# Overlapping the first two shared blocks of the feed-forward pipeline with the routing prologue: loads, transposes, matmuls and activations moved into the per-chunk loop

A Trainium2 kernel in raw Bass, reviewed for correctness before it was run.

## The reference

~~~python
import numpy as np
import jax
import jax.numpy as jnp
def _softmax(x, axis=-1):
    return jax.nn.softmax(x, axis=axis)
def _gelu(x):
    return jax.nn.gelu(x, approximate=True)
def _silu(x):
    return jax.nn.silu(x)
def _sigmoid(x):
    return jax.nn.sigmoid(x)
def _layernorm(x, axis=-1, eps=1e-05):
    m = jnp.mean(x, axis=axis, keepdims=True)
    v = jnp.var(x, axis=axis, keepdims=True)
    return (x - m) / jnp.sqrt(v + eps)
def _scatter_add(tgt, idx, src, axis=0):
    return tgt.at[idx].add(src)
def _segment_sum(src, seg, n):
    return jax.ops.segment_sum(src, seg, n)
kernel_name = 'mk_macaron_d1_jaxref_r8_ca2da3'
def setup_inputs(seed: int=0):
    np.random.seed(seed)
    _w = jnp.asarray
    def _L0_attn_setup():
        import jax, jax.numpy as jnp
        import numpy as np
        HEADS = 16
        def _split_heads(t, h):
            b, y, hd = t.shape
            d = hd // h
            return t.reshape(b, y, h, d).transpose(0, 2, 1, 3).reshape(b * h, y, d)
        def _merge_heads(t, b, h):
            bh, y, d = t.shape
            return t.reshape(b, h, y, d).transpose(0, 2, 1, 3).reshape(b, y, h * d)
        key = jax.random.key(seed)
        ks = jax.random.split(key, 5)
        B, S, D = (8, 512, 128)
        scale = 1.0 / np.sqrt(D)
        x = jax.random.normal(ks[0], (B, S, D), dtype=jnp.float32)
        Wq = jax.random.normal(ks[1], (D, D), dtype=jnp.float32) * scale
        Wk = jax.random.normal(ks[2], (D, D), dtype=jnp.float32) * scale
        Wv = jax.random.normal(ks[3], (D, D), dtype=jnp.float32) * scale
        Wo = jax.random.normal(ks[4], (D, D), dtype=jnp.float32) * scale
        return {'x': x, 'Wq': Wq, 'Wk': Wk, 'Wv': Wv, 'Wo': Wo}
    _L0_attn_in = _L0_attn_setup()
    def _L0_ffn_setup():
        import jax, jax.numpy as jnp
        import numpy as np
        B, S, DIM = (4, 256, 128)
        E, K, HID = (8, 2, 512)
        key = jax.random.key(seed)
        ks = jax.random.split(key, 8)
        init = lambda k, sh: jax.random.normal(k, sh, jnp.float32) * 0.02
        return {'x': jax.random.normal(ks[0], (B, S, DIM), jnp.float32), 'gate_w': init(ks[1], (DIM, E)), 'gate_b': jnp.zeros((E,), jnp.float32), 'w1': init(ks[2], (E, DIM, HID)), 'b1': jnp.zeros((E, HID), jnp.float32), 'w2': init(ks[3], (E, HID, DIM)), 'b2': jnp.zeros((E, DIM), jnp.float32), 'ws1': init(ks[4], (DIM, HID)), 'bs1': jnp.zeros((HID,), jnp.float32), 'ws2': init(ks[5], (HID, DIM)), 'bs2': jnp.zeros((DIM,), jnp.float32)}
    _L0_ffn_in = _L0_ffn_setup()
    _d = {'L0_attn_x': _L0_attn_in['x'], 'L0_attn_Wq': _L0_attn_in['Wq'], 'L0_attn_Wk': _L0_attn_in['Wk'], 'L0_attn_Wv': _L0_attn_in['Wv'], 'L0_attn_Wo': _L0_attn_in['Wo'], 'L0_ffn_gate_w': _L0_ffn_in['gate_w'], 'L0_ffn_gate_b': _L0_ffn_in['gate_b'], 'L0_ffn_w1': _L0_ffn_in['w1'], 'L0_ffn_b1': _L0_ffn_in['b1'], 'L0_ffn_w2': _L0_ffn_in['w2'], 'L0_ffn_b2': _L0_ffn_in['b2'], 'L0_ffn_ws1': _L0_ffn_in['ws1'], 'L0_ffn_bs1': _L0_ffn_in['bs1'], 'L0_ffn_ws2': _L0_ffn_in['ws2'], 'L0_ffn_bs2': _L0_ffn_in['bs2']}
    _x0 = _d['L0_attn_x']
    _d['L0_attn_x'] = jax.random.normal(jax.random.fold_in(jax.random.key(seed), 1), (32, 256, 128), dtype=_x0.dtype)
    del _x0
    return _d
def reference(L0_attn_x, L0_attn_Wq, L0_attn_Wk, L0_attn_Wv, L0_attn_Wo, L0_ffn_gate_w, L0_ffn_gate_b, L0_ffn_w1, L0_ffn_b1, L0_ffn_w2, L0_ffn_b2, L0_ffn_ws1, L0_ffn_bs1, L0_ffn_ws2, L0_ffn_bs2):
    def _L0_attn_ref(x, Wq, Wk, Wv, Wo):
        import jax, jax.numpy as jnp
        import numpy as np
        HEADS = 16
        def _split_heads(t, h):
            b, y, hd = t.shape
            d = hd // h
            return t.reshape(b, y, h, d).transpose(0, 2, 1, 3).reshape(b * h, y, d)
        def _merge_heads(t, b, h):
            bh, y, d = t.shape
            return t.reshape(b, h, y, d).transpose(0, 2, 1, 3).reshape(b, y, h * d)
        b = x.shape[0]
        h = HEADS
        q = _split_heads(x @ Wq.T, h)
        k = _split_heads(x @ Wk.T, h)
        v = _split_heads(x @ Wv.T, h)
        d = q.shape[-1]
        z = jnp.einsum('byq,byk->bkq', q, k) / jnp.sqrt(jnp.asarray(d, x.dtype))
        z = jax.nn.softmax(z, axis=-1)
        z = jnp.einsum('byz,bvy->bvz', z, v)
        z = _merge_heads(z, b, h)
        return z @ Wo.T
    def _L0_ffn_ref(x, gate_w, gate_b, w1, b1, w2, b2, ws1, bs1, ws2, bs2):
        import jax, jax.numpy as jnp
        import numpy as np
        B, S, DIM = (4, 256, 128)
        E, K, HID = (8, 2, 512)
        orig_shape = x.shape
        xf = x.reshape(-1, DIM)
        logits = xf @ gate_w + gate_b
        top_w, top_i = jax.lax.top_k(logits, K)
        gw = jax.nn.softmax(top_w, axis=-1).astype(xf.dtype)
        combine = (gw[:, :, None] * jax.nn.one_hot(top_i, E, dtype=xf.dtype)).sum(axis=1)
        out = jnp.zeros_like(xf)
        for e in range(E):
            h = jax.nn.gelu(xf @ w1[e] + b1[e], approximate=False)
            out = out + combine[:, e:e + 1] * (h @ w2[e] + b2[e])
        shared = jax.nn.gelu(xf @ ws1 + bs1, approximate=False) @ ws2 + bs2
        return (out + shared).reshape(orig_shape)
    x = L0_attn_x
    x = x + 0.5 * _L0_ffn_ref(_layernorm(x, axis=-1), L0_ffn_gate_w, L0_ffn_gate_b, L0_ffn_w1, L0_ffn_b1, L0_ffn_w2, L0_ffn_b2, L0_ffn_ws1, L0_ffn_bs1, L0_ffn_ws2, L0_ffn_bs2)
    x = x + _L0_attn_ref(_layernorm(x, axis=-1), L0_attn_Wq, L0_attn_Wk, L0_attn_Wv, L0_attn_Wo)
    x = x + 0.5 * _L0_ffn_ref(_layernorm(x, axis=-1), L0_ffn_gate_w, L0_ffn_gate_b, L0_ffn_w1, L0_ffn_b1, L0_ffn_w2, L0_ffn_b2, L0_ffn_ws1, L0_ffn_bs1, L0_ffn_ws2, L0_ffn_bs2)
    return x
_drawn_inputs = setup_inputs
def setup_inputs(seed=0):
    import zlib
    import numpy as np
    out = dict(_drawn_inputs(seed))
    spreads = {'L0_ffn_gate_b': (0.0, 0.1),
     'L0_ffn_b1': (0.0, 0.416),
     'L0_ffn_b2': (0.0, 0.1),
     'L0_ffn_bs1': (0.0, 0.317),
     'L0_ffn_bs2': (0.0, 0.1)}
    factors = {}
    for name, (base, spread) in spreads.items():
        noise = np.random.default_rng([zlib.crc32(name.encode()), seed]).standard_normal(out[name].shape)
        drawn = base * np.exp(spread * noise) if base else spread * noise
        out[name] = jnp.asarray(drawn.astype(out[name].dtype))
    for name, factor in factors.items():
        out[name] = (out[name] * factor).astype(out[name].dtype)
    return out
~~~

## The kernel before

This version passed the check below.

Parts that the change does not touch are left out, as marked.

~~~python
from contextlib import ExitStack
import numpy as np
import concourse.bass as bass
from concourse import mybir
F32 = mybir.dt.float32
BF16 = mybir.dt.bfloat16
I32 = mybir.dt.int32
ALU = mybir.AluOpType
ACT = mybir.ActivationFunctionType
AX = mybir.AxisListType
P = 128
HEAD = 8
EPS = 1e-5
BIG = 3.0e38
TILES = 8
HALF = TILES // 2
SEQS = TILES // 2
CHUNK = TILES * P
BT = 4
BLOCK = BT * P
STEPS = 8
RING = 4
AHEAD = 5
HIGH_ON_ACT = True
FREE = 12
HBANK = [0, 1, 2, 0, 1, 2, 0, 1, 2, 0, 1, 2, 0, 1, 2, 1]
def back(pattern, at):
    n = len(pattern)
    return next(d for d in range(1, n + 1) if pattern[(at - d) % n] == pattern[at % n])
def macaron_block(nc, x, wq, wk, wv, wo, gate_w, gate_b, w1, b1, w2, b2, ws1, bs1, ws2, bs2, out):
    batch, seq, dim = x.shape
    experts, _, hidden = w1.shape
    HC = hidden // P
    NX = experts + 1
    SH = experts
    tokens = batch * seq
    groups = 2
    chunks = tokens // CHUNK
    per_group = chunks // groups
    gtok = tokens // groups
    SHARED = gtok // BLOCK
    ROUTED = (2 * gtok - experts) // BLOCK + experts
    NB = per_group * STEPS
    ROUTED_AT = NB - ROUTED
    RT = ROUTED
    assert dim == P and seq == 2 * P and HC == 4
    assert SHARED <= ROUTED_AT < STEPS + AHEAD
    CAP = gtok + BLOCK
    DUMMY = experts * CAP
    SROW = DUMMY + BLOCK
    NR = SROW + gtok
    NE = 4 * NB + 8
    K2 = 2 * TILES
    E_BASE = float(np.exp(1.0))
    EXP_BASE = float(np.exp(1.0 / np.sqrt(HEAD)))
    with ExitStack() as ctx:
        def sb(name, shape, dt=F32):
            return ctx.enter_context(nc.sbuf_tensor(name, shape, dt))
        def sem(name):
            return ctx.enter_context(nc.semaphore(name))
        def psum(name, shape, dt=F32):
            return ctx.enter_context(nc.psum_tensor(name, shape, dt))
        xbuf = nc.dram_tensor("slots_in", [4 * NR, 2 * P], BF16, kind="Internal").ap()
        ybuf = [nc.dram_tensor(f"slots_out{g}", [NB * BLOCK, P], F32, kind="Internal").ap() for g in range(groups)]
        X = sb("X", [P, chunks * TILES, P])
# ... lines 66 to 197 left out
        x_v = x.rearrange("(c b) (p j) d -> c p b j d", b=SEQS, j=2)
        def norm_count(L, s, which):
            if L < 2:
                return s + L * per_group
# ... lines 202 to 235 left out
        def chunk_of(L, s):
            return s + (L % groups) * per_group
        def parity(L, s):
            return (s + 1) % 2 if L == 0 else 0
        def wait_apart(eng, sem, value):
# ... lines 241 to 243 left out
            return nc.values_load(table[0:1, bass.ds(n, 1)], engines=[eng.engine], min_val=0, max_val=most,
                                  skip_runtime_bounds_check_because="the table is built from counts that bound its values")
        def first_buffer(L):
            return (L * per_group) - 2
        def buffer_free(eng, sems, per_stage, L, s):
            if L == 0:
                if s >= 2:
                    eng.wait_ge(sems[parity(L, s)], per_stage + (0 if parity(L, s) else 16))
            else:
                eng.wait_ge(sems[0], s * per_stage + (first_buffer(L) * per_stage + 16))
        block = ctx.enter_context(nc.Block())
        @block.sync
        def _(sp):
            for t in range(RING):
                sp.sem_inc(y_stored[t], 16)
            sp.sem_inc(shared_stored[0], 16)
            def load_x(c):
                sp.dma_start(X[:, c * TILES:(c + 1) * TILES, :].rearrange("p (b j) d -> p b j d", b=SEQS),
                             x_v[c]).then_inc(xload[c // per_group], 16)
            def load_expert(n):
                e = SH if n == 0 else n - 1
                if n >= 2:
                    sp.wait_ge(w_lo, 2 * (n - 1))
                sp.dma_start(wst[:, n % 2, 0, :], ws1 if e == SH else w1[e]).then_inc(wload[n % 2], 16)
                sp.dma_start(wst[:, n % 2, 1, :].rearrange("p (j d) -> p j d", j=HC),
                             (ws2 if e == SH else w2[e]).rearrange("(j p) d -> p j d", p=P)).then_inc(wload[n % 2], 16)
            def store_shared(L, s):
                wait_apart(sp, split_lo, s + (L * per_group + 1))
                row = s * CHUNK + ((L * NR) + SROW)
                sp.dma_start(xbuf[bass.ds(row, CHUNK), :].rearrange("(p t) d -> p t d", t=TILES),
                             xhl[:, parity(L, s), :, :]).then_inc(shared_stored[parity(L, s)], 16)
            def load_block(n, slot):
                if not isinstance(n, int) or n >= RING:
                    wait_apart(sp, turned, n + (FREE - RING + 1))
                row = look_up(sp, rtab, n, 4 * NR - BLOCK)
                sp.dma_start(xin[:, slot, :, :], xbuf[bass.ds(row, BLOCK), :].rearrange("(p j) d -> p j d", j=BT))\
                    .then_inc(block_in[slot], 16)
            def store_block(L, s, u):
                n = s * STEPS + ((L - 1) * NB + u)
                wait_apart(sp, y_ready, n + (1 + FREE))
                row = s * (STEPS * BLOCK) + u * BLOCK
                sp.dma_start(ybuf[(L - 1) % groups][bass.ds(row, BLOCK), :].rearrange("(p j) d -> p j d", j=BT),
                             yout[:, u % RING, :, :]).then_inc(y_stored[u % RING], 16)
            def pad_slots(L):
                sp.wait_ge(table_ready, L + 1)
# ... lines 289 to 293 left out
            def fetch_shared(L, s):
                wait_apart(sp, combined, s + ((L - 2) * per_group + FREE))
                sp.dma_start(ysh[:, :, :], ybuf[L % groups][bass.ds(s * CHUNK, CHUNK), :].rearrange("(p t) d -> p t d", t=TILES))\
                    .then_inc(shared_back, 16)
            def store_chunk(L, s):
                c = chunk_of(L, s)
                wait_apart(sp, combined, s + ((L - 2) * per_group + FREE + 1))
                for b in range(SEQS):
                    src = X[:, bass.ds(c * TILES + 2 * b, 2), :]
                    dst = out[bass.ds(c * SEQS + b, 1)].rearrange("a (p j) d -> (a p) j d", j=2)
                    sp.dma_start(dst, src).then_inc(stored, 16)
            for c in range(per_group):
                load_x(c)
                if c == 0:
# ... lines 308 to 310 left out
                    sp.dma_start(gb[:, :], gate_b.rearrange("(a e) -> a e", a=1).to_broadcast([P, experts])).then_inc(aload, 16)
                    sp.dma_start(b1row[0:experts * HC, :], b1.rearrange("e (j p) -> (e j) p", p=P)).then_inc(aload, 16)
                    sp.dma_start(b1row[experts * HC:NX * HC, :], bs1.rearrange("(j p) -> j p", p=P)).then_inc(aload, 16)
                    sp.dma_start(b2row[0:experts, :], b2).then_inc(aload, 16)
                    sp.dma_start(b2row[experts:NX, :], bs2.rearrange("(a d) -> a d", a=1)).then_inc(aload, 16)
            load_expert(0)
            load_expert(1)
            for c in range(per_group, chunks):
                load_x(c)
            sp.wait_ge(const_ready, 1)
            for g in range(1, 4):
                sp.dma_start(xbuf[g * NR + DUMMY:g * NR + DUMMY + BLOCK, :].rearrange("(p j) d -> p j d", j=BT),
                             zero[:, :, :]).then_inc(zero_ready, 16)
            for s in range(per_group):
                store_shared(0, s)
                load_expert(2 * s + 2) if 2 * s + 2 < NX else None
                load_expert(2 * s + 3) if 2 * s + 3 < NX else None
            sp.wait_ge(zero_ready, 48)
            sp.wait_ge(scattered[0], 16)
            for i in range(2):
                sp.wait_ge(shared_stored[i], 32 + (0 if i else 16))
            sp.wait_ge(scattered[1], 2 * 16 * K2)
            sp.wait_ge(const_ready, 2)
            sp.sem_inc(turned, FREE)
            for n in range(AHEAD):
                load_block(n, n % RING)
            def blocks_and_chunks(L, s):
                first = isinstance(s, int)
                if L < 4:
                    wait_apart(sp, shared_stored[0], s * 16 + (16 * (first_buffer(L) + 1)))
                if L >= 2 and not first:
                    fetch_shared(L, s)
                for u in range(STEPS):
                    n = s * STEPS + ((L - 1) * NB + u)
                    if L >= 2 and first and u == 1:
                        for t in range(RING):
                            sp.wait_ge(y_stored[t], 16 * (NB // RING * (L - 1) + 1 + (t < u)))
                        fetch_shared(L, s)
                    if u + AHEAD == ROUTED_AT:
                        if L == 1:
                            wait_apart(sp, scattered[0], s * (16 * K2) + (16 * K2 * first_buffer(L) + 16))
                        elif first:
                            pad_slots(L - 1)
                            sp.wait_ge(scattered[0], 16 * K2 * first_buffer(L) + 16)
                    load_block(n + AHEAD, (u + AHEAD) % RING)
                    store_block(L, s, u)
# ... lines 357 to 363 left out
            for t in range(RING):
                sp.wait_ge(y_stored[t], 16 * (NB // RING * 4 + 1))
            with sp.Fori(0, per_group) as s:
                fetch_shared(5, s)
                store_chunk(5, s)
            sp.wait_ge(stored, 16 * SEQS * chunks)
            for t in range(RING):
                sp.wait_ge(y_stored[t], 16 * (NB // RING * 4 + 1))
            for t in range(RING):
                sp.wait_ge(block_in[t], 16 * (NB // RING * 4 + 1 + (t < AHEAD - RING)))
        @block.gpsimd
        def _(pool):
            pool.memset(zero[:, :, :], 0.0).then_inc(const_ready, 1)
            order = [0]
            def put(inst):
# ... lines 379 to 409 left out
            pool.affine_select(out=mk, in_=mk, compare_op=ALU.is_ge, fill=0.0, base=HEAD - 1,
                               pattern=[[HEAD, P // HEAD], [0, HEAD]], channel_multiplier=-1).then_inc(const_ready, 1)
            pool.dma_start(xbuf[DUMMY:DUMMY + BLOCK, :].rearrange("(p j) d -> p j d", j=BT), zero[:, :, :]).then_inc(scattered[0], 16)
            pool.sem_inc(combined, FREE)
            def root(n):
                pool.wait_ge(var_ready, n + 1)
                pool.tensor_tensor(rstd[:, :], ve[:, :], mhalf[:, :], ALU.pow).then_inc(rstd_ready, 1)
# ... lines 417 to 419 left out
            def head_exp(t):
                pool.wait_ge(hd_ready, t + 1)
                pool.tensor_tensor(hex_[:, :, :], expbase[:, :].rearrange("p (b i) -> p b i", b=SEQS), hd2[:, :, :], ALU.pow)\
                    .then_inc(exp_ready, 1)
            def scatter(r, par, rows=range(K2)):
                if rows[0] == 0:
                    pool.wait_ge(split_lo, r + 1)
                    wait_apart(pool, idx_ready, r + 1)
                for a in rows:
                    pool.indirect_dma_start(xbuf[:, :], bass.IndirectOffsetOnAxis(idx[:, par, a:a + 1], 0),
                                            xhl[:, par, a % TILES, :], None).then_inc(scattered[par], 16)
            def gather(L, s, par=0, rows=range(K2)):
                k = s + (L - 2) * per_group
                c = chunk_of(L, s)
                if rows[0] == 0:
                    pool.wait_ge(combined, k + (FREE - (1 if L == 5 and s > 0 else 0)))
                    pool.tensor_copy(gidx[:, par, :], gix[:, bass.ds(c, 1), :].rearrange("p a k -> p (a k)"))\
                        .then_inc(gidx_ready, 1)
                    wait_apart(pool, gidx_ready, k + 1)
                for a in rows:
                    pool.indirect_dma_start(yg[:, par, a, :], None, ybuf[L % groups][:, :],
                                            bass.IndirectOffsetOnAxis(gidx[:, par, a:a + 1], 0)).then_inc(gathered[par], 16)
            for s in range(per_group):
                root(norm_count(0, s, 1))
                if s > 0:
                    scatter(s - 1, parity(0, s - 1))
                gate_exp(s)
            with pool.Fori(0, per_group) as s:
                root(norm_count(1, s, 1))
                scatter(s + (per_group - 1), 0)
                gate_exp(s + per_group)
            def part(a, b):
                return range(a * K2 // 8, b * K2 // 8)
            def outputs_stored(L):
                pool.wait_ge(table_ready, L - 1)
                for t in range(RING):
                    pool.wait_ge(y_stored[t], 16 * (NB // RING * (L - 1) + 1))
            for L in range(2, 4):
                outputs_stored(L)
                gather(L, 0)
                if L > 2:
                    gate_exp(L * per_group - 1)
                scatter(L * per_group - 1, 0, part(0, 3))
# ... lines 463 to 467 left out
                gather(L, 1, 0, part(1, 8))
                def rest(s, last):
                    r = s + (L * per_group - 1)
                    gate_exp(r)
# ... lines 472 to 490 left out
            for s in range(per_group):
                gather(5, s, s % 2)
            pool.wait_ge(scattered[0], 16 + 16 * K2 * first_buffer(4))
        @block.tensor
        def _(pe):
            pe.wait_ge(aload, 160)
            pe.wait_ge(const_ready, 2)
            for n, m in enumerate((0, 1, 3)):
                pe.transpose(c0[:, n, :], watt[:, m, :], idf[:, :])
            pe.transpose(c0[:, 3, 0:NX * HC], b1row[:, :], idf[0:NX * HC, 0:NX * HC])
            pe.transpose(c0[:, 3, NX * HC:NX * HC + NX], b2row[:, :], idf[0:NX, 0:NX]).then_inc(wT_ready, 1)
            pe.wait_ge(wT_sb, 5)
            def turn_half(n, h, bank=None):
                pe.wait_ge(xn_ready, n + 1)
                if h == 1 and bank is None:
                    pe.wait_ge(xnT_ready, n * 2 + 1)
                for t in range(HALF):
                    last = pe.transpose((bank or c0)[:, t, :], xn[:, h * HALF + t, :], idf[:, :])
                last.then_inc(xn_turned, 1)
            def turn_both(n):
                turn_half(n, 0)
                turn_half(n, 1, c1)
            def gate(n, r):
                pe.wait_ge(xnT_ready, n * 2 + 2)
                for t in range(TILES):
                    last = pe.matmul(c1[:, 0, t * experts:(t + 1) * experts], xnT[:, t * P:(t + 1) * P], gw[:, :],
                                     start=True, stop=True)
                last.then_inc(gate_done, 1)
            def rank(r):
                pe.wait_ge(assign_ready, r + 1)
# ... lines 521 to 523 left out
                for t in range(1, TILES):
                    last = pe.matmul(o[:, t:, :], onesb[:, :], assign[:, 0:TILES - t, :], start=False, stop=t == TILES - 1)
                last.then_inc(rank_done, 1)
            def count(L):
                pe.wait_ge(sums_ready, L + 1)
                pe.matmul(c1[:, 0, 0:experts], onesb[:, :], asum[:, :], start=True, stop=True).then_inc(count_done, 1)
            def att_gram(n, t):
                pe.wait_ge(xn_ready, n + 1)
                for b in range(SEQS):
                    for j in range(2):
                        v = xn[:, 2 * b + j, :]
                        last = pe.matmul(c1[:, b, :], v, v, start=j == 0, stop=j == 1)
                last.then_inc(gram_done, 1)
            def att_product(ready, t, lhsT, rhs, done):
                pe.wait_ge(ready, t + 1)
                for b in range(SEQS):
                    last = pe.matmul(c1[:, b, :], lhsT[:, b, :], rhs, start=True, stop=True)
                last.then_inc(done, 1)
            def att_out(n, t):
                pe.wait_ge(weff_sb, t + 1)
                pe.wait_ge(xnT_ready, n * 2 + 2)
                for h, bank in enumerate((c0, c1)):
                    for a in range(HALF):
                        tile = h * HALF + a
                        last = pe.matmul(bank[:, a, :], xnT[:, tile * P:(tile + 1) * P], weff[:, tile // 2, :],
                                         start=True, stop=True)
                    last.then_inc(att_done, 1)
            def turn_block(n, slot, landed):
                pe.wait_ge(block_in[slot], landed)
                pe.wait_ge(xT_ready, n + FREE)
                for h in range(2):
                    for j in range(BT):
                        last = pe.transpose(tps[:, h, j, :], xin[:, slot, j, h * P:(h + 1) * P], idb[:, :])
                last.then_inc(turned, 1)
            def up(n, u, e):
                slot = u % RING
                pe.wait_ge(xT_ready, n + FREE + 1)
                for j in range(HC):
                    at = HC * slot + j
                    bank = hps[HBANK[at]]
                    pe.wait_ge(gelu_done, n * HC + (j + 1 - back(HBANK, at) + FREE))
                    wh = w1h[:, bass.ds(e, 1), j * P:(j + 1) * P].rearrange("p a d -> p (a d)")
                    wl = w1l[:, bass.ds(e, 1), j * P:(j + 1) * P].rearrange("p a d -> p (a d)")
                    pe.matmul(bank[:, :], wh, xT[:, slot, 0, :], start=True, stop=False)
                    pe.matmul(bank[:, :], wh, xT[:, slot, 1, :], start=False, stop=False)
                    pe.matmul(bank[:, :], wl, xT[:, slot, 0, :], start=False, stop=True).then_inc(up_done, 1)
            def turn_y(n, u):
                pe.wait_ge(yT_ready, n + (1 + FREE))
                pe.wait_ge(y_ready, n + FREE)
                for t in range(BT):
                    last = pe.transpose(yps[:, t, :], yT[:, u % 2, t * P:(t + 1) * P], idf[:, :])
                last.then_inc(y_turned, 1)
            def down(n, u, e):
                g = u % 2
                pe.wait_ge(yT_ready, n + FREE)
                for j in range(HC):
                    if j == 0:
                        pe.wait_ge(hi0_done, n + 1)
                        pe.wait_ge(lo_done, n * 2 + 1)
                    if j == HC // 2:
                        pe.wait_ge(lo_done, n * 2 + 2)
                    wh = w2h[:, bass.ds(e, 1), j * P:(j + 1) * P].rearrange("p a d -> p (a d)")
                    wl = w2l[:, bass.ds(e, 1), j * P:(j + 1) * P].rearrange("p a d -> p (a d)")
                    pe.matmul(ytps[:, :], wh, gh[:, g, j, :], start=j == 0, stop=False)
                    pe.matmul(ytps[:, :], wh, gl[:, g, j, :], start=False, stop=False)
                    last = pe.matmul(ytps[:, :], wl, gh[:, g, j, :], start=False, stop=j == HC - 1)
                last.then_inc(down_done, 1)
            pe.sem_inc(down_done, FREE)
            for s in range(per_group):
                n1 = norm_count(0, s, 1)
                turn_both(n1)
                gate(n1, s)
                rank(s)
            count(0)
            pe.wait_ge(w_lo, 2 * NX)
            turn_block(0, 0, 16)
            turn_block(1, 1, 16)
            up(0, 0, SH)
            turn_block(2, 2, 16)
            up(1, 1, SH)
            down(0, 0, SH)
            def blocks_and_chunks(L, s):
                first = isinstance(s, int)
                n0 = norm_count(L, s, 0)
                n1 = norm_count(L, s, 1)
                t_ = s + (L - 2) * per_group
                Lt, st = tail_of(L, s)
                pieces = place(L, s, [
                    ("rank", lambda: rank(st + Lt * per_group)),
                    ("count", lambda: count(L - 1)),
                    ("gram", lambda: att_gram(n0, t_)),
                    ("turn0a", lambda: turn_half(n0, 0)),
                    ("ga", lambda: att_product(gram_sb, t_, gram, wkT[:, :], a_done)),
                    ("turn0b", lambda: turn_half(n0, 1)),
                    ("scores", lambda: att_product(a_sb, t_, gA, wqT[:, :], scores_done)),
                    ("ct", lambda: att_product(prob_ready, t_, prob, watt[:, 2, :], ct_done)),
# ... lines 620 to 641 left out
        def _(act):
            act.wait_ge(wT_ready, 1)
            for n, m in enumerate((wqT, wkT, woT)):
                act.activation(m[:, :], c0[:, n, :], ACT.Copy).then_inc(wT_sb, 1)
            act.activation(b1t[:, :], c0[:, 3, 0:NX * HC], ACT.Copy).then_inc(wT_sb, 1)
            act.activation(b2t[:, :], c0[:, 3, NX * HC:NX * HC + NX], ACT.Copy).then_inc(wT_sb, 1)
            def weights_high(n):
                e = SH if n == 0 else n - 1
# ... lines 650 to 652 left out
            def split_high(L, s):
                act.wait_ge(xn_ready, norm_count(L, s, 1) + 1)
                buffer_free(act, scattered, 16 * K2, L, s)
                buffer_free(act, shared_stored, 16, L, s)
                act.activation(xhl[:, parity(L, s), :, 0:P], xn[:, :, :], ACT.Copy).then_inc(split_hi, 1)
            def take_xnT(n, h, bank=None):
                act.wait_ge(xn_turned, n * 2 + (h + 2))
                act.activation(xnT[:, h * HALF * P:(h + 1) * HALF * P], (bank or c0)[:, :, :].rearrange("p t d -> p (t d)"), ACT.Copy)\
                    .then_inc(xnT_ready, 1)
            def take(done, t, dst, kept):
                act.wait_ge(done, t + 1)
                act.activation(dst[:, :, :], c1[:, :, :], ACT.Copy).then_inc(kept, 1)
            def gelus(n, u, js, e):
                slot = u % RING
                for j in js:
                    act.wait_ge(up_done, n * HC + (j + 1))
                    if j == 0:
                        act.wait_ge(down_done, n + (FREE - 1))
                    act.activation(g32[:, u % 2, j, :], hps[HBANK[HC * slot + j]][:, :], ACT.Gelu,
                                   bias=b1t[:, bass.ds(e * HC + j, 1)]).then_inc(gelu_done, 1)
            def high(n, u, half):
                act.wait_ge(gelu_done, n * HC + (2 * half + 2 + FREE))
                act.activation(gh[:, u % 2, 2 * half:2 * half + 2, :], g32[:, u % 2, 2 * half:2 * half + 2, :], ACT.Copy)\
                    .then_inc((hi0_done, hi1_done)[half], 1)
            def take_yT(n, u, e):
                act.wait_ge(down_done, n + (1 + FREE))
                act.wait_ge(y_turned, n + (FREE - 1))
                act.activation(yT[:, u % 2, :], ytps[:, :], ACT.Identity, bias=b2t[:, bass.ds(e, 1)]).then_inc(yT_ready, 1)
            def take_y(n, u, stored_before):
                act.wait_ge(y_turned, n + (1 + FREE))
                act.wait_ge(y_stored[u % RING], stored_before)
                act.activation(yout[:, u % RING, :, :], yps[:, :, :], ACT.Copy).then_inc(y_ready, 1)
            act.sem_inc(xn_turned, 1)
            act.sem_inc(gelu_done, FREE)
            act.sem_inc(y_ready, FREE)
            act.sem_inc(yT_ready, FREE)
            act.sem_inc(y_turned, FREE)
            weights_high(0)
            for s in range(per_group):
                split_high(0, s)
                take_xnT(norm_count(0, s, 1), 0)
                take_xnT(norm_count(0, s, 1), 1, c1)
                weights_high(2 * s + 1)
                weights_high(2 * s + 2)
            act.wait_ge(const_ready, 2)
            for n in range(2):
                gelus(n, n, (0, 1), SH)
                high(n, n, 0)
                gelus(n, n, (2, 3), SH)
                if HIGH_ON_ACT:
                    high(n, n, 1)
            take_yT(0, 0, SH)
            def blocks_and_chunks(L, s):
                first = isinstance(s, int)
                n0 = norm_count(L, s, 0)
                n1 = norm_count(L, s, 1)
                t_ = s + (L - 2) * per_group
                pieces = place(L, s, [
                    ("gram", lambda: take(gram_done, t_, gram, gram_sb)),
                    ("turn0a", lambda: take_xnT(n0, 0)),
                    ("ga", lambda: take(a_done, t_, gA, a_sb)),
                    ("turn0b", lambda: take_xnT(n0, 1)),
                    ("ct", lambda: take(ct_done, t_, cT, ct_sb)),
                    ("weff", lambda: take(weff_done, t_, weff, weff_sb)),
                    ("turn1", lambda: (take_xnT(n1, 0), take_xnT(n1, 1, c1))),
                    ("split", lambda: split_high(L, s))])
                e_next = look_up(act, etab, s * STEPS + ((L - 1) * NB + 1), SH)
                for u in range(STEPS):
                    n = s * STEPS + ((L - 1) * NB + u)
                    if u == ROUTED_AT - 2 and first:
                        act.wait_ge(table_ready, L)
                    e_down, e_next = e_next, look_up(act, etab, n + 2, SH)
                    gelus(n + 2, u + 2, (0, 1), e_next)
                    high(n + 2, u + 2, 0)
                    gelus(n + 2, u + 2, (2, 3), e_next)
                    if HIGH_ON_ACT:
                        high(n + 2, u + 2, 1)
                    for piece in pieces[2 * u]:
                        piece()
                    take_y(n, u, s * (16 * STEPS // RING) + 16 * ((L - 1) * NB // RING + u // RING + 1))
                    take_yT(n + 1, u + 1, e_down)
                    for piece in pieces[2 * u + 1]:
                        piece()
            act.wait_ge(table_ready, 1)
            for L in range(1, 5):
                iterations(act, L, blocks_and_chunks)
        @block.vector
        def _(dve):
            class Order:
                base, n = 0, 0
            def step(inst):
                Order.n += 1
                inst.then_inc(dve_order, 1)
            def settle():
                dve.wait_ge(dve_order, Order.base + Order.n)
            def weights_low(n):
                e = SH if n == 0 else n - 1
                dve.wait_ge(w_hi, 2 * n + 2)
                dve.tensor_tensor(w1l[:, e, :], wst[:, n % 2, 0, :], w1h[:, e, :], ALU.subtract).then_inc(w_lo, 1)
                dve.tensor_tensor(w2l[:, e, :], wst[:, n % 2, 1, :], w2h[:, e, :], ALU.subtract).then_inc(w_lo, 1)
            def tile_of(c, t):
                return X[:, bass.ds(c * TILES + t, 1), :].rearrange("p a d -> p (a d)")
            def stats(c, n):
                for t in range(TILES):
                    step(dve.bn_stats(st6[:, t, :], tile_of(c, t)))
                wait_apart(dve, dve_order, Order.base + Order.n)
                for t in range(TILES):
                    step(dve.bn_aggr(mv[:, t, :], st6[:, t, :]))
                settle()
                dve.tensor_scalar(ve[:, :], mv[:, :, 1], EPS, None, ALU.add).then_inc(var_ready, 1)
            def normalise(c, n):
                dve.wait_ge(rstd_ready, n + 1)
                dve.wait_ge(xn_turned, n * 2 + 1)
                for t in range(TILES):
                    last = dve.tensor_scalar(xn[:, t, :], tile_of(c, t),
                                             mv[:, t, 0:1], rstd[:, t:t + 1], ALU.subtract, ALU.mult)
                last.then_inc(xn_ready, 1)
            def split_low(L, s):
                par = parity(L, s)
# ... lines 772 to 827 left out
            TAIL_STEPS = 12 + 5 + 4
            ROUTE_STEPS = 2 * TILES + TAIL_STEPS
            COMBINE_STEPS = 2 * TILES
            ATT_STEPS = 2 * TILES + 6 + 2
# ... lines 832 to 879 left out
            TABLE_STEPS = 24
            def note_sums():
                settle()
                dve.tensor_copy(arow[:, 0:1], asum[:, 0:1]).then_inc(sums_ready, 1)
            def combine_choice(L, s, ch, par=0, times=None):
                k = s + (L - 2) * per_group
                c = chunk_of(L, s)
                if ch == 0:
                    dve.wait_ge(gathered[par], (k + 1 if times is None else times) * (16 * K2))
                else:
                    settle()
# ... lines 891 to 894 left out
            def combine_shared(L, s):
# ... lines 896 to 899 left out
                dve.scalar_tensor_tensor(xa, ysh[:, :, :], 0.5, xa, ALU.mult, ALU.add).then_inc(combined, 1)
                wait_apart(dve, combined, k + (1 + FREE))
            def att_soft1(t):
                dve.wait_ge(scores_done, t + 1)
# ... lines 904 to 911 left out
            def att_soft2(t):
# ... lines 913 to 919 left out
                for b in range(SEQS):
                    last = dve.tensor_tensor(prob[:, b, :].rearrange("p (k i) -> p k i", i=HEAD),
                                             mask[:, :].rearrange("p (k i) -> p k i", i=HEAD),
                                             hp[:, b, :].unsqueeze(1).to_broadcast([P, P // HEAD, HEAD]), ALU.mult)
                last.then_inc(prob_ready, 1)
            def att_add(L, s, t):
                c = chunk_of(L, s)
                for h, bank in enumerate((c0, c1)):
                    dve.wait_ge(att_done, t * 2 + (h + 1))
                    xa = X[:, bass.ds(c * TILES + h * HALF, HALF), :]
                    dve.tensor_tensor(xa, bank[:, :, :], xa, ALU.add).then_inc(att_added, 1)
                wait_apart(dve, att_added, t * 2 + 2)
            ATT_STEPS -= 2
            def take_xT(n, u):
                dve.wait_ge(turned, n + (1 + FREE))
                dve.tensor_copy(xT[:, u % RING, :, :].rearrange("p h s -> p (h s)"),
                                tps[:, :, :, :].rearrange("p h a b -> p (h a b)")).then_inc(xT_ready, 1)
            def split_block(n, u):
                g = u % 2
                dve.wait_ge(hi0_done, n + 1)
                dve.tensor_tensor(gl[:, g, 0:2, :], g32[:, g, 0:2, :], gh[:, g, 0:2, :], ALU.subtract).then_inc(lo_done, 1)
                if not HIGH_ON_ACT:
                    dve.wait_ge(gelu_done, n * HC + (4 + FREE))
                    dve.tensor_copy(gh[:, g, 2:4, :], g32[:, g, 2:4, :]).then_inc(hi1_done, 1)
                dve.wait_ge(hi1_done, n + 1)
                dve.tensor_tensor(gl[:, g, 2:4, :], g32[:, g, 2:4, :], gh[:, g, 2:4, :], ALU.subtract).then_inc(lo_done, 1)
            dve.sem_inc(xT_ready, FREE)
            dve.wait_ge(const_ready, 2)
            dve.wait_ge(aload, 160)
            dve.wait_ge(xload[0], 16 * per_group)
            total = 0
            for s in range(per_group):
                Order.base, Order.n = total, 0
                n1 = norm_count(0, s, 1)
                stats(s, n1)
                if s == 0:
                    weights_low(0)
                normalise(s, n1)
                split_low(0, s)
                weights_low(2 * s + 1)
                route(0, s)
                weights_low(2 * s + 2)
                slots(0, s)
                weights(0, s)
                assert Order.n == ROUTE_STEPS, Order.n
                total += ROUTE_STEPS
            Order.base, Order.n = total, 0
            note_sums()
            table(0)
            assert Order.n == TABLE_STEPS, Order.n
            total += TABLE_STEPS
            for n in range(2):
                take_xT(n, n)
            split_block(0, 0)
            take_xT(2, 2)
            split_block(1, 1)
            dve.wait_ge(xload[1], 16 * per_group)
            def blocks_and_chunks(L, s):
                n0 = norm_count(L, s, 0)
                n1 = norm_count(L, s, 1)
                t_ = s + (L - 2) * per_group
                c = chunk_of(L, s)
                tail = tail_of(L, s)
                pieces = place(L, s, [
                    ("route", lambda: route(*tail)),
                    ("slots", lambda: slots(*tail)),
                    ("weights", lambda: weights(*tail)),
                    ("combine0", lambda: combine_choice(L, s, 0)),
                    ("combine1", lambda: combine_choice(L, s, 1)),
                    ("combine2", lambda: combine_shared(L, s)),
                    ("stats0", lambda: stats(c, n0)),
# ... lines 991 to 1007 left out
            CHUNK_STEPS = {1: ROUTE_STEPS, 2: ROUTE_STEPS + COMBINE_STEPS + ATT_STEPS,
                           3: ROUTE_STEPS + COMBINE_STEPS + ATT_STEPS, 4: COMBINE_STEPS}
            FIRST_STEPS = {2: ROUTE_STEPS - TAIL_STEPS + COMBINE_STEPS + ATT_STEPS + TABLE_STEPS,
# ... lines 1011 to 1031 left out
_INS = ['L0_attn_x', 'L0_attn_Wq', 'L0_attn_Wk', 'L0_attn_Wv', 'L0_attn_Wo', 'L0_ffn_gate_w', 'L0_ffn_gate_b',
        'L0_ffn_w1', 'L0_ffn_b1', 'L0_ffn_w2', 'L0_ffn_b2', 'L0_ffn_ws1', 'L0_ffn_bs1', 'L0_ffn_ws2', 'L0_ffn_bs2']
def kernel(**inputs):
# ... lines 1035 to 1040 left out
    for name in _INS:
        a = _np.ascontiguousarray(inputs[name])
        arrays[f"in_{name}_dram"] = a
        args.append(nc.dram_tensor(f"in_{name}_dram", a.shape, _mybir.dt.from_np(a.dtype), kind="ExternalInput").ap())
    shape = arrays["in_L0_attn_x_dram"].shape
    args.append(nc.dram_tensor("out_0_dram", shape, _mybir.dt.float32, kind="ExternalOutput").ap())
# ... lines 1047 to 1050 left out
~~~

## The change

The prologue used to normalise and route all four chunks of the first group before the block pipeline began. The change starts the pipeline inside that loop. Blocks 0 to 3 are loaded once the first two chunks are stored; block 0 is turned and put through its up matmuls at the end of the third chunk, and block 1's up and block 0's down run inside the fourth. The statistics of the next chunk also move ahead of the routing weights of the current one, and the `HIGH_ON_ACT` switch is removed.

~~~diff
--- before.py
+++ after.py
@@ -20,9 +20,8 @@
 BLOCK = BT * P
 STEPS = 8
 RING = 4
 AHEAD = 5
-HIGH_ON_ACT = True
 FREE = 12
 HBANK = [0, 1, 2, 0, 1, 2, 0, 1, 2, 0, 1, 2, 0, 1, 2, 1]
 def back(pattern, at):
     n = len(pattern)
@@ -255,8 +254,9 @@
         @block.sync
         def _(sp):
             for t in range(RING):
                 sp.sem_inc(y_stored[t], 16)
+            sp.sem_inc(turned, FREE)
             sp.sem_inc(shared_stored[0], 16)
             def load_x(c):
                 sp.dma_start(X[:, c * TILES:(c + 1) * TILES, :].rearrange("p (b j) d -> p b j d", b=SEQS),
                              x_v[c]).then_inc(xload[c // per_group], 16)
@@ -322,18 +322,23 @@
                 sp.dma_start(xbuf[g * NR + DUMMY:g * NR + DUMMY + BLOCK, :].rearrange("(p j) d -> p j d", j=BT),
                              zero[:, :, :]).then_inc(zero_ready, 16)
             for s in range(per_group):
                 store_shared(0, s)
-                load_expert(2 * s + 2) if 2 * s + 2 < NX else None
-                load_expert(2 * s + 3) if 2 * s + 3 < NX else None
+                for n in (2 * s + 2, 2 * s + 3):
+                    if n < NX:
+                        load_expert(n)
+                if s == 1:
+                    for i in range(2):
+                        sp.wait_ge(shared_stored[i], 16 + (0 if i else 16))
+                    sp.wait_ge(const_ready, 2)
+                    for n in range(RING):
+                        load_block(n, n)
             sp.wait_ge(zero_ready, 48)
-            sp.wait_ge(scattered[0], 16)
             for i in range(2):
                 sp.wait_ge(shared_stored[i], 32 + (0 if i else 16))
+            sp.wait_ge(scattered[0], 16)
             sp.wait_ge(scattered[1], 2 * 16 * K2)
-            sp.wait_ge(const_ready, 2)
-            sp.sem_inc(turned, FREE)
-            for n in range(AHEAD):
+            for n in range(RING, AHEAD):
                 load_block(n, n % RING)
             def blocks_and_chunks(L, s):
                 first = isinstance(s, int)
                 if L < 4:
@@ -438,13 +443,14 @@
                     wait_apart(pool, gidx_ready, k + 1)
                 for a in rows:
                     pool.indirect_dma_start(yg[:, par, a, :], None, ybuf[L % groups][:, :],
                                             bass.IndirectOffsetOnAxis(gidx[:, par, a:a + 1], 0)).then_inc(gathered[par], 16)
+            root(norm_count(0, 0, 1))
             for s in range(per_group):
-                root(norm_count(0, s, 1))
-                if s > 0:
-                    scatter(s - 1, parity(0, s - 1))
                 gate_exp(s)
+                if s < per_group - 1:
+                    root(norm_count(0, s + 1, 1))
+                    scatter(s, parity(0, s))
             with pool.Fori(0, per_group) as s:
                 root(norm_count(1, s, 1))
                 scatter(s + (per_group - 1), 0)
                 gate_exp(s + per_group)
@@ -591,18 +597,22 @@
             pe.sem_inc(down_done, FREE)
             for s in range(per_group):
                 n1 = norm_count(0, s, 1)
                 turn_both(n1)
+                if s == per_group - 1:
+                    turn_block(2, 2, 16)
+                    up(1, 1, SH)
                 gate(n1, s)
+                if s == per_group - 1:
+                    down(0, 0, SH)
                 rank(s)
+                if s == per_group - 2:
+                    pe.wait_ge(w_lo, 2)
+                    turn_block(0, 0, 16)
+                    turn_block(1, 1, 16)
+                    up(0, 0, SH)
             count(0)
             pe.wait_ge(w_lo, 2 * NX)
-            turn_block(0, 0, 16)
-            turn_block(1, 1, 16)
-            up(0, 0, SH)
-            turn_block(2, 2, 16)
-            up(1, 1, SH)
-            down(0, 0, SH)
             def blocks_and_chunks(L, s):
                 first = isinstance(s, int)
                 n0 = norm_count(L, s, 0)
                 n1 = norm_count(L, s, 1)
@@ -681,8 +691,13 @@
             def take_y(n, u, stored_before):
                 act.wait_ge(y_turned, n + (1 + FREE))
                 act.wait_ge(y_stored[u % RING], stored_before)
                 act.activation(yout[:, u % RING, :, :], yps[:, :, :], ACT.Copy).then_inc(y_ready, 1)
+            def hidden_values(n):
+                gelus(n, n, (0, 1), SH)
+                high(n, n, 0)
+                gelus(n, n, (2, 3), SH)
+                high(n, n, 1)
             act.sem_inc(xn_turned, 1)
             act.sem_inc(gelu_done, FREE)
             act.sem_inc(y_ready, FREE)
             act.sem_inc(yT_ready, FREE)
@@ -691,18 +706,15 @@
             for s in range(per_group):
                 split_high(0, s)
                 take_xnT(norm_count(0, s, 1), 0)
                 take_xnT(norm_count(0, s, 1), 1, c1)
+                if s == per_group - 1:
+                    hidden_values(1)
+                    take_yT(0, 0, SH)
                 weights_high(2 * s + 1)
                 weights_high(2 * s + 2)
-            act.wait_ge(const_ready, 2)
-            for n in range(2):
-                gelus(n, n, (0, 1), SH)
-                high(n, n, 0)
-                gelus(n, n, (2, 3), SH)
-                if HIGH_ON_ACT:
-                    high(n, n, 1)
-            take_yT(0, 0, SH)
+                if s == per_group - 2:
+                    hidden_values(0)
             def blocks_and_chunks(L, s):
                 first = isinstance(s, int)
                 n0 = norm_count(L, s, 0)
                 n1 = norm_count(L, s, 1)
@@ -724,10 +736,9 @@
                     e_down, e_next = e_next, look_up(act, etab, n + 2, SH)
                     gelus(n + 2, u + 2, (0, 1), e_next)
                     high(n + 2, u + 2, 0)
                     gelus(n + 2, u + 2, (2, 3), e_next)
-                    if HIGH_ON_ACT:
-                        high(n + 2, u + 2, 1)
+                    high(n + 2, u + 2, 1)
                     for piece in pieces[2 * u]:
                         piece()
                     take_y(n, u, s * (16 * STEPS // RING) + 16 * ((L - 1) * NB // RING + u // RING + 1))
                     take_yT(n + 1, u + 1, e_down)
@@ -937,43 +948,39 @@
             def split_block(n, u):
                 g = u % 2
                 dve.wait_ge(hi0_done, n + 1)
                 dve.tensor_tensor(gl[:, g, 0:2, :], g32[:, g, 0:2, :], gh[:, g, 0:2, :], ALU.subtract).then_inc(lo_done, 1)
-                if not HIGH_ON_ACT:
-                    dve.wait_ge(gelu_done, n * HC + (4 + FREE))
-                    dve.tensor_copy(gh[:, g, 2:4, :], g32[:, g, 2:4, :]).then_inc(hi1_done, 1)
                 dve.wait_ge(hi1_done, n + 1)
                 dve.tensor_tensor(gl[:, g, 2:4, :], g32[:, g, 2:4, :], gh[:, g, 2:4, :], ALU.subtract).then_inc(lo_done, 1)
             dve.sem_inc(xT_ready, FREE)
             dve.wait_ge(const_ready, 2)
             dve.wait_ge(aload, 160)
             dve.wait_ge(xload[0], 16 * per_group)
-            total = 0
+            stats(0, norm_count(0, 0, 1))
+            weights_low(0)
             for s in range(per_group):
-                Order.base, Order.n = total, 0
+                last = s == per_group - 1
                 n1 = norm_count(0, s, 1)
-                stats(s, n1)
-                if s == 0:
-                    weights_low(0)
                 normalise(s, n1)
                 split_low(0, s)
                 weights_low(2 * s + 1)
+                if last:
+                    split_block(0, 0)
+                    take_xT(2, 2)
                 route(0, s)
                 weights_low(2 * s + 2)
                 slots(0, s)
+                if not last:
+                    stats(s + 1, n1 + 1)
                 weights(0, s)
-                assert Order.n == ROUTE_STEPS, Order.n
-                total += ROUTE_STEPS
-            Order.base, Order.n = total, 0
+                if s == per_group - 2:
+                    take_xT(0, 0)
+                    take_xT(1, 1)
             note_sums()
+            split_block(1, 1)
             table(0)
-            assert Order.n == TABLE_STEPS, Order.n
-            total += TABLE_STEPS
-            for n in range(2):
-                take_xT(n, n)
-            split_block(0, 0)
-            take_xT(2, 2)
-            split_block(1, 1)
+            total = per_group * ROUTE_STEPS + TABLE_STEPS
+            assert Order.n == total, (Order.n, total)
             dve.wait_ge(xload[1], 16 * per_group)
             def blocks_and_chunks(L, s):
                 n0 = norm_count(L, s, 0)
                 n1 = norm_count(L, s, 1)
~~~

## The check

The check is the build for the chip, then a run in the instruction-level simulator with its race detector on. The run must end, and the outputs must be finite and agree with the reference within bounds. The ways it can end:

A. it passes
B. a data race: two accesses to the same memory (SBUF, PSUM or DRAM) that nothing orders, a PSUM bank conflict among them
C. a semaphore race: a wait that different increments can meet, or an increment or clear that is not ordered with a wait and can change what the wait sees
D. deadlock or hang: instructions wait on each other for ever, whether the build finds the cycle, the simulator stops, or the run times out
E. NaN or inf turns up in an output or on the way
F. wrong values: finite, but they differ from the reference by more than the check allows
G. a read of memory that was never written or still holds another tile's data, or an access out of bounds
H. the build refuses the kernel: no space, an operand or instruction that the hardware rules do not allow, or a check of the builder such as low-precision accumulation
I. the chip stops the program with an error

## The review, before the run

Sizes: 8192 tokens give `chunks` = 8, `per_group` = 4, `NX` = 9, `NB` = 32, `ROUTED_AT` = 9. The changed loops run s = 0..3, so `per_group - 2` is s = 2 and the last trip is s = 3.

**Cross-engine order on the last trip (least trusted).** SP, ACT, PE and DVE now mix pipeline work into the prologue, so the program orders must agree. At s = 3 they are:
- ACT: `split_high(0,3)`, two `take_xnT`, `hidden_values(1)`, `take_yT(0, 0, SH)`, then `weights_high(7)`, `weights_high(8)`.
- PE: `turn_both(3)`, `turn_block(2)`, `up(1)`, `gate(3)`, `down(0)`, `rank(3)`.
- DVE: `normalise`, `split_low`, `weights_low(7)`, then `split_block(0, 0)`, `take_xT(2, 2)`, `route`.

The waits are:
- `take_yT(0)` has `act.wait_ge(down_done, n + (1 + FREE))`, which is 13. `pe.sem_inc(down_done, FREE)` gives 12, so `down(0)` must finish.
- `down(0)` has `pe.wait_ge(lo_done, n * 2 + 1)` and then `n * 2 + 2`. In the code shown, `lo_done` rises only in `split_block`, so it is 0 until `split_block(0, 0)`.
- DVE reaches that call only after `weights_low(7)`, which has `dve.wait_ge(w_hi, 2 * n + 2)`, which is 16. After trip 2, ACT has run `weights_high(0..6)`, so `w_hi` is 14.
- The missing two increments come from `weights_high(7)`, which stands behind `take_yT(0)` on ACT.

So ACT waits for PE, PE for DVE, and DVE for ACT. No initial credit breaks the ring: the listed `sem_inc` calls do not touch `w_hi` or `lo_done`. The body of `weights_high` is not shown, but two increments per call is the only count that fits `2 * n + 2`. The old code ran all of `weights_high` before any `gelus`, so it had no such ring.

**Whether something stops earlier.**
- Trip 2 completes. PE turns block 0 (`xT_ready` 12), and block 1 waits for 13 from `take_xT(0, 0)`, which follows `weights(0, 2)`. `slots(0, 2)`, which stands ahead of it on DVE, needs `rank(2)`, already issued.
- `up(0)` at j = 3 needs `gelu_done` 13. `hidden_values(0)` supplies it after `up_done` 1.
- At trip 3, `up(1)` at j = 3 needs `gelu_done` 17, which is the first gelu of `hidden_values(1)`. ACT gets there after `take_xnT(3)`, fed by `turn_both(3)`.
- All engines therefore arrive at the ring.

**Checked and found safe.**
- Block loads: `shared_stored[0]` >= 32 and `[1]` >= 16 are exactly chunks 1 and 0 (parity 0 and 1, with 16 credit on `[0]`). Blocks 0 to 3 are the rows of those two chunks.
- `turned` credit: moved to the start of SP, before any load that PE depends on. Block 4 waits for 13, the turn of block 0.
- Expert loads: at s = 1, `load_expert(5)` needs `w_lo` 8 from `weights_low(3)`, which does not depend on the block loads.
- `pe.wait_ge(w_lo, 2)`: covers both low halves of `SH`, loaded as n = 0. The other experts' columns are disjoint.
- PSUM: `tps`, `hps`, `yps` and `ytps` already ran beside the `c0`/`c1` pieces in the main loop. `tps` reuse is ordered by `xT_ready`.
- `stats(s + 1)` before `weights(s)`: `mv` and `rstd` were consumed by `normalise(s)`, and `ve` was read by `root(s)` before `rstd_ready`.
- `dve_order`: base plus count keeps the same running value, and the final assert totals the same steps.
- GpSimd: root, gate and scatter come out in the same sequence as before.
- Shapes, dtypes and numerics are untouched.

Some bodies are not shown (`rank`, `route`, `slots`, the `rtab` initialisation), so a small chance remains for a race or a stale read. The ring does not depend on them.

Chances: A 3%, B 2%, C 1%, D 91%, E 0.5%, F 0.5%, G 1%, H 1%, I 0%.
Forecast: D

## The result

The version deadlocked.

~~~text
DeadlockException: Deadlock detected!
simulate(): machine quiescent with 53 timeline(s) still parked — deadlock:
  core 0 I-10544: parked on SemWait { wait: SyncWait { sync_type: semaphore, id: 123, ant_name: Some("down_done"), wait_mode: sem_ge_imm, wait_value: Some(13), wait_reg: None }, receive_overhead_ns: 4 }
  core 0 I-14481: parked on SemWait { wait: SyncWait { sync_type: semaphore, id: 104, ant_name: Some("w_hi"), wait_mode: sem_ge_imm, wait_value: Some(16), wait_reg: None }, receive_overhead_ns: 7 }
  core 0 I-14482: parked on DeviceAcquire { device: Engine { engine: DVE, component: WAIT_STAGE }, role: OTHER, parts: DeviceParts { mask: 65535, mode: 0 } }
  core 0 I-14484: parked on DeviceAcquire { device: Engine { engine: DVE, component: WAIT_STAGE }, role: OTHER, parts: DeviceParts { mask: 65535, mode: 0 } }
  core 0 I-14486: parked on DeviceAcquire { device: Engine { engine: DVE, component: WAIT_STAGE }, role: OTHER, parts: DeviceParts { mask: 65535, mode: 0 } }
  core 0 I-14488: parked on DeviceAcquire { device: Engine { engine: DVE, component: WAIT_STAGE }, role: OTHER, parts: DeviceParts { mask: 65535, mode: 0 } }
  core 0 I-14490: parked on DeviceAcquire { device: Engine { engine: DVE, component: WAIT_STAGE }, role: OTHER, parts: DeviceParts { mask: 65535, mode: 0 } }
  core 0 I-14492: parked on DeviceAcquire { device: Engine { engine: DVE, component: WAIT_STAGE }, role: OTHER, parts: DeviceParts { mask: 65535, mode: 0 } }
  core 0 I-14494: parked on DeviceAcquire { device: Engine { engine: DVE, component: WAIT_STAGE }, role: OTHER, parts: DeviceParts { mask: 65535, mode: 0 } }
  core 0 I-14496: parked on DeviceAcquire { device: Engine { engine: DVE, component: WAIT_STAGE }, role: OTHER, parts: DeviceParts { mask: 65535, mode: 0 } }
  core 0 I-14504: parked on DeviceAcquire { device: Engine { engine: DVE, component: ISSUE_QUEUE }, role: OTHER, parts: DeviceParts { mask: 65535, mode: 0 } }
  core 0 I-169: parked on SemWait { wait: SyncWait { sync_type: semaphore, id: 151, ant_name: Some("table_ready"), wait_mode: sem_ge_imm, wait_value: Some(1), wait_reg: None }, receive_overhead_ns: 0 }
  core 0 I-2148: parked on SemWait { wait: SyncWait { sync_type: semaphore, id: 142, ant_name: Some("dlog_ready"), wait_mode: sem_ge_imm, wait_value: Some(4), wait_reg: None }, receive_overhead_ns: 35 }
  core 0 I-2150: parked on DeviceAcquire { device: Engine { engine: Pool, component: WAIT_STAGE }, role: OTHER, parts: DeviceParts { mask: 65535, mode: 0 } }
  core 0 I-3469: parked on
~~~

## The repair

A later version passed the same check. Against the failing version:

~~~diff
--- before.py
+++ after.py
@@ -703,23 +703,23 @@
             act.sem_inc(yT_ready, FREE)
             act.sem_inc(y_turned, FREE)
             weights_high(0)
             for s in range(per_group):
                 split_high(0, s)
                 take_xnT(norm_count(0, s, 1), 0)
                 take_xnT(norm_count(0, s, 1), 1, c1)
                 if s == per_group - 1:
                     hidden_values(1)
-                    take_yT(0, 0, SH)
                 weights_high(2 * s + 1)
                 weights_high(2 * s + 2)
                 if s == per_group - 2:
                     hidden_values(0)
+            take_yT(0, 0, SH)
             def blocks_and_chunks(L, s):
                 first = isinstance(s, int)
                 n0 = norm_count(L, s, 0)
                 n1 = norm_count(L, s, 1)
                 t_ = s + (L - 2) * per_group
                 pieces = place(L, s, [
                     ("gram", lambda: take(gram_done, t_, gram, gram_sb)),
                     ("turn0a", lambda: take_xnT(n0, 0)),
                     ("ga", lambda: take(a_done, t_, gA, a_sb)),
@@ -956,22 +956,22 @@
             dve.wait_ge(aload, 160)
             dve.wait_ge(xload[0], 16 * per_group)
             stats(0, norm_count(0, 0, 1))
             weights_low(0)
             for s in range(per_group):
                 last = s == per_group - 1
                 n1 = norm_count(0, s, 1)
                 normalise(s, n1)
                 split_low(0, s)
-                weights_low(2 * s + 1)
                 if last:
                     split_block(0, 0)
                     take_xT(2, 2)
+                weights_low(2 * s + 1)
                 route(0, s)
                 weights_low(2 * s + 2)
                 slots(0, s)
                 if not last:
                     stats(s + 1, n1 + 1)
                 weights(0, s)
                 if s == per_group - 2:
                     take_xT(0, 0)
                     take_xT(1, 1)
~~~

## Which parts matter

Each of these was run through the same check:

- only the part of the repair at lines 969 to 969 (from `route(0, s)`) of the failing version: failed with a data race ("RaceCondition: Single-core race (core 0) / WRITE(w1l) without proper synchronization with prior op WRITE(w1l) which is DVE instruction #29, but this WRITE is only synchronized with DVE instructions through #27. / Prior Instruction I-14227 : DVE TensorTensor wait:S[w_hi]>=4 out=[dt.bfloat16@w1l_set:[[4608, 128], [1, 512]]] in=[dt.float32@wst_set+1024:[[2048, 128], [1, 512]], dt.bfloat16@w1h_set:[[4608, 128], [1, 512]]] op=AluOpType.subtract  update:S[w_lo]++1")
- the repair without its part at lines 712 to 712 (from `take_yT(0, 0, SH)`) of the failing version: failed with a data race ("RaceCondition: Single-core race (core 0) / WRITE(yT) without proper synchronization with prior op WRITE(yT) which is Activation instruction #44, but this WRITE is only synchronized with Activation instructions through #42. / Prior Instruction I-10545 : ACT Activation wait:S[y_turned]>=11 out=[dt.float32@yT_set:[[1024, 128], [1, 512]]] in=[dt.float32@ytps_set:[[512, 128], [1, 512]], dt.float32@b2t_set+8:[[9, 128], [1, 1]], 1, 0] func=ActivationFunctionType.Identity  update:S[yT_ready]++1")
- the repair without its part at lines 965 to 965 (from `weights_low(2 * s + 1)`) of the failing version: failed with a data race ("RaceCondition: Single-core race (core 0) / WRITE(w1l) without proper synchronization with prior op WRITE(w1l) which is DVE instruction #29, but this WRITE is only synchronized with DVE instructions through #27. / Prior Instruction I-14227 : DVE TensorTensor wait:S[w_hi]>=4 out=[dt.bfloat16@w1l_set:[[4608, 128], [1, 512]]] in=[dt.float32@wst_set+1024:[[2048, 128], [1, 512]], dt.bfloat16@w1h_set:[[4608, 128], [1, 512]]] op=AluOpType.subtract  update:S[w_lo]++1")
- only the part of the repair at lines 712 to 712 (from `take_yT(0, 0, SH)`) of the failing version: deadlocked, as before
- only the part of the repair at lines 717 to 717 (from `def blocks_and_chunks(L, s):`) of the failing version: deadlocked, as before
- only the part of the repair at lines 965 to 965 (from `weights_low(2 * s + 1)`) of the failing version: deadlocked, as before

## Why

**The fault.** On the last prologue trip (s = 3), three engines wait on one another in a ring. The lines are `take_yT(0, 0, SH)` placed before `weights_high(2 * s + 1)` on ACT, and `weights_low(2 * s + 1)` placed before `split_block(0, 0)` on DVE.

**Order of events, with s = 3:**
- ACT runs `split_high`, two `take_xnT` and `hidden_values(1)`, then reaches `take_yT(0, 0, SH)`. Its wait is `act.wait_ge(down_done, n + (1 + FREE))`, which is 0 + 1 + 12 = 13. The credit gives 12. `weights_high(7)` and `weights_high(8)` stand behind it.
- PE runs `turn_both`, `turn_block(2, 2, 16)`, `up(1, 1, SH)` and `gate`, then `down(0, 0, SH)`. There it needs `lo_done` >= 1. In the printed code only `split_block` raises `lo_done`.
- DVE runs `normalise` and `split_low`, then `weights_low(7)`. Its wait is `dve.wait_ge(w_hi, 2 * n + 2)`, which is 16. ACT has run `weights_high(0)` to `weights_high(6)`, worth 14. `split_block(0, 0)` stands behind this wait.

So ACT waits for PE's `down_done`, PE waits for DVE's `lo_done`, and DVE waits for ACT's `w_hi`. The message shows both outer waits: I-10544 on `down_done` 13 and I-14481 on `w_hi` 16. The DVE entries on `WAIT_STAGE` and `ISSUE_QUEUE` fit instructions queued behind I-14481. The printed list breaks off before any PE wait on `lo_done`, so that link rests on the code.

In the old code ACT ran every `weights_high` before any prologue gelu, and DVE ran every `weights_low` before `split_block`. No such ring existed.

**What the repair does.** It makes two moves. DVE now runs `split_block(0, 0)` and `take_xT(2, 2)` before `weights_low(7)`. `split_block(0, 0)` needs only `hi0_done` and `hi1_done` from `hidden_values(0)`, which ACT issued at s = 2, so `lo_done` rises without `weights_high(7)`. ACT now runs `take_yT(0, 0, SH)` after the loop, so `w_hi` reaches 16 without `down_done`. Each move removes a different link of the ring. This is a cure: the order changes, and no wait is weakened.

**What the part runs decide.** Each move was cut into a deletion and an insertion, so no run applied exactly one whole move.
- The two runs that race on `w1l` insert `weights_low(2 * s + 1)` without deleting the old call. The prior write waits for `w_hi` >= 4, which is `weights_low(1)` (2 * 1 + 2) at s = 0. The call runs twice.
- The run that races on `yT` has the whole DVE move and calls `take_yT` both in and after the loop. The prior write, I-10545, is the activation after the wait that was parked before. If the detector reports as instructions execute, ACT got past that wait with the DVE move alone.
- Inserting the late `take_yT` alone leaves the ring whole.
- Deleting the early `take_yT` alone leaves no `take_yT(0)`. By the code, that opens the ring at `w_hi`, but `turn_y(0)` and `down(1)` then lack `yT_ready` 13.
- Deleting `weights_low(2 * s + 1)` alone starves `load_expert(4)`, which needs `w_lo` 6 when only 4 can arrive.

The messages of these three deadlocks are not printed, so these three readings come from the code.

**Smallest repair.** By the code, either whole move should be enough to break the ring (not run as a single move). Nothing printed shows whether each version would pass the complete check.

**Not settled.** The owners of the `table_ready` and `dlog_ready` waits are not fixed by the printed lines. A `dlog_ready` wait for 4 would fit GpSimd waiting for the fourth chunk's routing, which stands behind `weights_low(7)` on DVE.

## On a chip

The chip would hang too: none of the three increments can arrive, whatever the timing, because the ACT and DVE queues are strict FIFO and the PE matmul cannot pass its own wait. This rests on the code's program order and on the Trainium skill, whose page on debugging hangs names an unsatisfiable set of semaphore waits as a cause of kernel hangs.

## The review in hindsight

The review was right, and for the right reason. What decided it was writing out the s = 3 program order of ACT, PE and DVE side by side, then putting numbers on the waits: `down_done` 13 against a credit of 12, and `w_hi` 16 against 14 from seven calls of `weights_high`. Both numbers appear in the tool's message. It also showed that the engines get as far as the ring, by following `xT_ready` and `gelu_done` through trips 2 and 3. It inferred two increments per `weights_high` from the wait `2 * n + 2`, since the body is left out, and said so; the parked `w_hi` 16 fits.

The safe-list is thinner in one place. The PSUM line argues from the old main loop rather than working out the new neighbours in the prologue. The repaired version keeps that overlap and passes, so the conclusion held.

## What to carry to other kernels

When work from a later phase is moved into an earlier loop on several engines, write each engine's order for the changed trip side by side and follow every wait to the line that raises it. A producer that stands behind another wait on its own engine is where a ring can close; here the old order had run all weight splits before the pipeline began. When judging part runs of a move, treat its deletion and its insertion as one piece: half a move drops or doubles a call and can fail for a reason of its own.
